# A change to a kernel

A Trainium2 kernel in raw Bass. Each change is traced through the code before it is run; then its result is given, and at the end why.

## The inputs

From the reference program:

~~~python
kernel_name = 'mk_seq_postln_d1_jaxref_r4_b7ea01'
_drawn_inputs = setup_inputs
def setup_inputs(seed: int=0):
    np.random.seed(seed)
    _w = jnp.asarray
    def _L0_attn_setup():
        import jax, jax.numpy as jnp
        import numpy as np
        key = jax.random.key(seed)
        k1, k2, k3 = jax.random.split(key, 3)
        B, S, D, N = (2, 512, 256, 16)
        H = D // N
        x = jax.random.normal(k1, (B, S, D), dtype=jnp.float32)
        W_qkv = jax.random.normal(k2, (N, D, 3 * H), dtype=jnp.float32) / np.sqrt(D).astype(np.float32)
        W_out = jax.random.normal(k3, (N, H, D), dtype=jnp.float32) / np.sqrt(D).astype(np.float32)
        return {'x': x, 'W_qkv': W_qkv, 'W_out': W_out}
    _L0_attn_in = _L0_attn_setup()
    def _L0_ffn_setup():
        import jax, jax.numpy as jnp
        import numpy as np
        B, S, D = (4, 512, 256)
        P = 9
        DM = D // 4
        EPS = 1e-05
        def _mix(x, mix_kernel):
            xp = jnp.pad(x, ((0, 0), (1, 1), (0, 0)))
            return mix_kernel[0] * xp[:, :-2] + mix_kernel[1] * xp[:, 1:-1] + mix_kernel[2] * xp[:, 2:]
        def _layernorm(h, gamma, beta):
            mu = jnp.mean(h, axis=-1, keepdims=True)
            var = jnp.var(h, axis=-1, keepdims=True)
            return (h - mu) * jax.lax.rsqrt(var + EPS) * gamma + beta
        key = jax.random.key(seed)
        ks = jax.random.split(key, 12)
        sc_in = 1.0 / np.sqrt(D)
        sc_mid = 1.0 / np.sqrt(DM)
        return {'x': jax.random.normal(ks[0], (B, S, D), dtype=jnp.float32), 'mix_kernel': jax.random.normal(ks[1], (3, D), dtype=jnp.float32) * 0.5, 'W1': jax.random.normal(ks[2], (P, D, DM), dtype=jnp.float32) * sc_in, 'b1': jnp.zeros((P, DM), dtype=jnp.float32), 'W2': jax.random.normal(ks[3], (P, DM, D), dtype=jnp.float32) * sc_mid, 'b2': jnp.zeros((P, D), dtype=jnp.float32), 'Wo1': jax.random.normal(ks[4], (D, DM), dtype=jnp.float32) * sc_in, 'bo1': jnp.zeros((DM,), dtype=jnp.float32), 'Wo2': jax.random.normal(ks[5], (DM, P), dtype=jnp.float32) * sc_mid, 'bo2': jnp.zeros((P,), dtype=jnp.float32), 'gamma': jnp.ones((D,), dtype=jnp.float32), 'beta': jnp.zeros((D,), dtype=jnp.float32)}
    _L0_ffn_in = _L0_ffn_setup()
    _d = {'L0_attn_x': _L0_attn_in['x'], 'L0_attn_W_qkv': _L0_attn_in['W_qkv'], 'L0_attn_W_out': _L0_attn_in['W_out'], 'L0_ffn_mix_kernel': _L0_ffn_in['mix_kernel'], 'L0_ffn_W1': _L0_ffn_in['W1'], 'L0_ffn_b1': _L0_ffn_in['b1'], 'L0_ffn_W2': _L0_ffn_in['W2'], 'L0_ffn_b2': _L0_ffn_in['b2'], 'L0_ffn_Wo1': _L0_ffn_in['Wo1'], 'L0_ffn_bo1': _L0_ffn_in['bo1'], 'L0_ffn_Wo2': _L0_ffn_in['Wo2'], 'L0_ffn_bo2': _L0_ffn_in['bo2'], 'L0_ffn_gamma': _L0_ffn_in['gamma'], 'L0_ffn_beta': _L0_ffn_in['beta']}
    _x0 = _d['L0_attn_x']
    _d['L0_attn_x'] = jax.random.normal(jax.random.fold_in(jax.random.key(seed), 1), (8, 1024, 256), dtype=_x0.dtype)
    del _x0
    return _d
def setup_inputs(seed=0):
    import zlib
    import numpy as np
    out = dict(_drawn_inputs(seed))
    spreads = {'L0_ffn_b1': (0.0, 0.1),
     'L0_ffn_b2': (0.0, 0.1),
     'L0_ffn_bo1': (0.0, 0.1),
     'L0_ffn_bo2': (0.0, 0.1),
     'L0_ffn_gamma': (1.0, 0.2),
     'L0_ffn_beta': (0.0, 0.1)}
    factors = {}
    for name, (base, spread) in spreads.items():
        noise = np.random.default_rng([zlib.crc32(name.encode()), seed]).standard_normal(out[name].shape)
        drawn = base * np.exp(spread * noise) if base else spread * noise
        out[name] = jnp.asarray(drawn.astype(out[name].dtype))
    for name, factor in factors.items():
        out[name] = (out[name] * factor).astype(out[name].dtype)
    return out
~~~

## The kernel

This version passes the check below. Parts that the changes do not touch are left out, as marked.

~~~python
from contextlib import ExitStack
import concourse.bass as bass
from concourse import mybir
ALU = mybir.AluOpType
ACT = mybir.ActivationFunctionType
AX_X = mybir.AxisListType.X
F32 = mybir.dt.float32
BF16 = mybir.dt.bfloat16
P = 128
BATCH, SEQ, D = 8, 1024, 256
HEADS, HD = 16, 16
KC = D // P
TILES = SEQ // P
CHUNK = 512
CHUNKS = SEQ // CHUNK
CT = CHUNK // P
QUAD = 4
QUADS = HEADS // QUAD
SLOTS = BATCH * QUADS
PARTS = 3
TERMS = [(0, 0), (0, 1), (0, 2), (1, 0), (1, 1), (2, 0)]
TROWS = len(TERMS) * HD
# ... lines 23 to 26 left out
VW = 28
# ... lines 28 to 30 left out
RUNS = 64
# ... lines 32 to 34 left out
PATHS, DM = 9, 64
WEIGHT_DMAS = 16 * (4 + 3 * KC + 2 * ((PATHS + 1) * DM // P - 1) + 5)
# ... lines 37 to 44 left out
RBANKS = 2
LOADS = 16 * (2 * len(TERMS) + 1)
AHEAD = 5
# ... lines 48 to 51 left out
    eng.affine_select(out=tile[:, :], in_=tile[:, :], compare_op=ALU.not_equal, fill=1.0,
                      base=0, pattern=[[-1, P]], channel_multiplier=1).then_inc(done, 1)
# ... lines 54 to 57 left out
def load_piece(sp, quads, qk_parts, v_rows, b, j, first, end):
    qs, ks, vq, loaded = quads
    for d in range(first, end):
        if d == 2 * len(TERMS):
            sp.dma_start(vblocks(vq)[:, j, :, :].rearrange("p t v -> p (t v)"), v_quads(v_rows, b)[j])\
                .then_inc(loaded[j], 16)
            return
        i = d // 2
        dst, r, part = ((qs, 0, TERMS[i][0]), (ks, HEADS * HD, TERMS[i][1]))[d % 2]
        r += j * QUAD * HD
        sp.dma_start(dst[i:TROWS:len(TERMS), j, :, :],
                     qk_parts[b, r:r + QUAD * HD, part, :].rearrange("(n h) s -> h n s", h=HD))\
            .then_inc(loaded[j], 16)
def load_quad(sp, quads, qk_parts, v_rows, b, j):
    load_piece(sp, quads, qk_parts, v_rows, b, j, 0, 2 * len(TERMS) + 1)
class Maxima:
    def __init__(self, nc, ctx, consts, quads):
        def sem(name):
            return ctx.enter_context(nc.semaphore(name))
        self.ident, self.ident16, self.mask16 = consts
        self.qs, self.ks = quads[0], quads[1]
# ... lines 79 to 109 left out
    def rows(self, pe, unit, j, i):
        heads, qt = UNITS[i]
        q = slice(qt * P, (qt + 1) * P)
        for mask, products in self.banks(unit, i):
            for k, (out, h, s) in enumerate(products):
                wide = out.shape[1]
# ... lines 116 to 127 left out
    def turn(self, pe, ps_x, e):
        pe.transpose(ps_x, self.mx[:, e, :, :].rearrange("p n t -> p (n t)"), self.ident[:, :])\
          .then_inc(self.max_t, 1)
# ... lines 131 to 143 left out
    def send(self, sp, t, j):
        sp.wait_ge(self.max_split, 4 * t + 4)
# ... lines 146 to 152 stand in the diff
        def pb(name, shape, dt):
            return ctx.enter_context(nc.psum_tensor(name, shape, dt))
        def sem(name):
# ... lines 156 to 161 stand in the diff
        wqk = sb("p_wqk", [P, KC, QKM, P], F32)
        x_rows = x_in[:, :, :].rearrange("p (c t) d -> p c t d", c=CHUNKS)
        x_t = sb("p_x_t", [P, CHUNKS, KC, CHUNK], F32)
        cuts = [0]
        for size in (CHUNKS * QKM * PARTS * CHUNK // 2, CHUNKS * QUADS * CT * QUAD * VW):
            cuts.append(cuts[-1] + size)
        parts, v_sb = (space[:, a:b] for a, b in zip(cuts, cuts[1:]))
        parts = parts.bitcast(BF16).rearrange("p (c m i q) -> p c m i q", c=CHUNKS, m=QKM, i=PARTS)
# ... lines 170 to 172 left out
        ps_qk = pb("p_ps_qk", [P, QKM, CHUNK], F32)
        ps_v = pb("p_ps_v", [P, 2, D], F32)
        ps_m = pb("p_ps_m", [P, RBANKS, CHUNK], F32)
        ps_x = ps_m[0:QUAD * TILES, 1, 0:P]
        def ahead(b, c, s):
# ... lines 178 to 184 stand in the diff
        x_loaded = [sem(f"p_x_loaded{c}") for c in range(CHUNKS)]
        xt_made = sem("p_xt_made")
# ... lines 187 to 189 left out
        hi_done = sem("p_hi_done")
        rest_done = sem("p_rest_done")
# ... lines 192 to 209 stand in the diff
                        sp.wait_ge(lo_done, u * QKM + m + 1)
                        sp.dma_start(qk_parts[b, m * P:(m + 1) * P, :, c * CHUNK:(c + 1) * CHUNK],
                                     parts[:, c, m, :, :]).then_inc(parts_stored[c], 16)
                    sp.wait_ge(v_kept, 2 * u + 2)
                    half = CT * QUAD * VW
                    sp.dma_start(v_quads(v_rows, b)[:, :, c * half:(c + 1) * half].rearrange("j p x -> p j x"),
                                 v_sb[:, c, :, :, :].rearrange("p j t v -> p j (t v)"))\
                        .then_inc(v_stored[c], 16)
                PLAN = {(2, 0): (0, 0, 3), (2, 1): (0, 3, 6), (3, 0): (0, 6, 9), (3, 1): (0, 9, 13),
                        (4, 0): (1, 0, 3), (4, 1): (1, 3, 6), (5, 0): (1, 6, 9), (5, 1): (1, 9, 13),
# ... lines 220 to 237 stand in the diff
                    sp.wait_ge(parts_stored[c], 16 * QKM)
# ... lines 239 to 259 stand in the diff
                        pool.wait_ge(parts_stored[c], 16 * QKM * b)
                        for m in range(QKM):
                            pool.wait_ge(mid_done, u * QKM + m + 1)
# ... lines 263 to 269 stand in the diff
                for c in range(CHUNKS):
                    dve.memset(v_sb[:, c, :, :, :].rearrange("p j t (n v) -> p (j t) n v", v=HD)
# ... lines 272 to 282 stand in the diff
                        def unit(s):
                            if ahead(b, c, s):
                                v, i = ahead(b, c, s)
                                maxima.take(dve, ps_m[:, :, :], v, v, i)
                                if v and i == TURN:
                                    maxima.split(dve, ps_x, 0)
                        def remain(m):
                            if not isinstance(u, int) or u:
                                dve.wait_ge(lo_done, (u - 1) * QKM + m + 1)
                            dve.wait_ge(hi_done, u * QKM + m + 1)
# ... lines 293 to 299 left out
                        unit(3)
                        unit(4)
                        unit(5)
                        remain(2)
# ... lines 304 to 309 stand in the diff
                for b in range(AHEAD, BATCH):
                    turn(b)
            @block.scalar
            def _(act):
# ... lines 314 to 319 stand in the diff
                def middle(u, c, m):
                    act.wait_ge(rest_done, u * QKM + m + 1)
                    act.activation(parts[:, c, m, 1, :], rest[:, m, :], ACT.Copy).then_inc(mid_done, 1)
                def keep_v(u, c, r):
                    act.wait_ge(v_made, 2 * u + r + 1)
                    for k in range(2):
                        kept = act.activation(
                            v_sb[:, c, :, 2 * r:2 * r + 2, (3 * k + 1) * HD:(3 * k + 3) * HD],
                            ps_v[:, :, :].rearrange("p t (j k v) -> p j t k v", j=QUADS, k=2)[:, :, :, k, :],
                            ACT.Copy)
                    kept.then_inc(v_kept, 1)
                def turn(b, last):
# ... lines 332 to 337 stand in the diff
                            middle(u - 1, 1 - c, QKM - 1)
                        act.wait_ge(parts_stored[c], 16 * QKM * b)
                        high(u, c, 0)
                        high(u, c, 1)
# ... lines 342 to 366 stand in the diff
                        pe.wait_ge(xt_kept, KC * (b * CHUNKS + c) + k)
                    for t in range(CT):
                        ins = pe.transpose(ps_t[:, t * P:(t + 1) * P],
                                           x_rows[:, c, t, k * P:(k + 1) * P], ident[:, :])
                    ins.then_inc(xt_made, 1)
# ... lines 372 to 377 stand in the diff
                        pe.wait_ge(loaded[1], LOADS)
                    if v and i == TURN:
                        maxima.turn(pe, ps_x, 0)
                    if v and i == TURN + 1:
                        pe.wait_ge(maxima.max_split, 2)
                    maxima.rows(pe, ps_m[:, :, :], v, i)
                def turn(b, end):
                    for c in range(CHUNKS):
                        u = b * CHUNKS + c
                        ahead_of = (b, c + 1) if c + 1 < CHUNKS else None if end else (b + 1, 0)
                        def unit(s):
                            if ahead(b, c, s):
                                rows(*ahead(b, c, s))
# ... lines 391 to 396 stand in the diff
                            last.then_inc(qk_made, 1)
                        def values(r):
                            if not isinstance(u, int) or u or r:
                                pe.wait_ge(v_kept, 2 * u + r)
                            for t in range(2):
                                for k in range(KC):
                                    s = (2 * r + t) * P
                                    last = pe.matmul(ps_v[:, t, :].rearrange("p (n h) -> p n h", h=HD),
# ... lines 405 to 410 stand in the diff
                        pe.wait_ge(xt_kept, KC * (u + 1))
                        product(0)
                        unit(1)
                        product(1)
# ... lines 415 to 429 stand in the diff
                with pe.Fori(1, AHEAD) as b:
                    turn(b, False)
                for b in range(AHEAD, BATCH):
                    turn(b, b == BATCH - 1)
class Residual:
    def __init__(self, nc, ctx, inputs, x, heads_out):
        def sb(name, shape):
            return ctx.enter_context(nc.sbuf_tensor(name, shape, F32))
        def sem(name):
            return ctx.enter_context(nc.semaphore(name))
        self.x_in, self.a_in, _ = inputs
# ... lines 441 to 445 left out
        self.wsum = sb("a_wsum", [P, HD])
        self.sums = sb("a_sums", [P, P])
        self.inv = sb("a_inv", [P, 2, P])
        self.inv_in = sb("a_inv_in", [P, HEADS, TILES, QI])
        self.in_loaded = sem("a_in_loaded")
        self.aw_sb = sb("a_aw_sb", [P, TILES, D])
# ... lines 452 to 528 left out
class Head:
    def __init__(self, nc, ctx):
        def sb(name, shape):
            return ctx.enter_context(nc.sbuf_tensor(name, shape, F32))
        def sem(name):
            return ctx.enter_context(nc.semaphore(name))
        sizes = [TILES * D, TILES * D, KC * (SEQ + 2), KC * SEQ, KC * SEQ]
        self.space = sb("h_space", [P, sum(sizes)])
# ... lines 537 to 550 left out
        self.const_made = sem("f_head_const")
# ... lines 552 to 556 left out
        self.xt_made = sem("f_xt_made")
# ... lines 558 to 564 left out
    def constants(self, pool):
        pool.memset(self.half[:, :], -0.5).then_inc(self.const_made, 1)
        for k in range(KC):
            pool.memset(self.x1_t[:, k, 0:SEQ + 2:SEQ + 1], 0.0).then_inc(self.const_made, 1)
# ... lines 569 to 574 left out
    def normalize(self, dve):
# ... lines 576 to 585 left out
        dve.tensor_scalar(self.ve_a[:, :], self.mv_a[:, :, 1], EPS, None, ALU.add).then_inc(self.ve_done, 1)
# ... lines 587 to 592 left out
    def transposes(self, pe, bank, g, k, ident):
# ... lines 594 to 596 left out
        ins.then_inc(self.xt_made, 1)
    def mix(self, dve, banks, mixk):
        for g in range(CHUNKS):
            for k in range(KC):
                dve.wait_ge(self.xt_made, KC * g + k + 1)
                dve.tensor_copy(self.x1_t[:, k, 1 + g * CHUNK:1 + (g + 1) * CHUNK], banks[KC * g + k])\
                   .then_inc(self.xt_kept, 1)
        for k in range(KC):
# ... lines 605 to 608 left out
            dve.scalar_tensor_tensor(out=self.mixa[:, k, :], in0=self.x1_t[:, k, 1:SEQ + 1],
                                     scalar=mixk[:, 1, k:k + 1], in1=self.mixa[:, k, :],
                                     op0=ALU.mult, op1=ALU.add).then_inc(self.chain, 1)
            dve.wait_ge(self.chain, 3 + k)
# ... lines 613 to 619 stand in the diff
        def pb(name, shape, dt):
            return ctx.enter_context(nc.psum_tensor(name, shape, dt))
        def sem(name):
# ... lines 623 to 629 stand in the diff
        COLS = [len(heads) * ((qt + 1) * P + P) for heads, qt in UNITS]
        WIDTHS = [160 + min(CHUNK, (c + 1) * CHUNK - kt * P) for c, kt in STEPS]
        ENDS = []
        for st in range(NST):
            due = sum(COLS) * sum(WIDTHS[:st + 1]) // sum(WIDTHS)
            ENDS.append(sum(sum(COLS[:i + 1]) <= due for i in range(NU)))
        SHARE = [range(a, b) for a, b in zip([0] + ENDS, ENDS)]
        PB = 3
# ... lines 638 to 645 stand in the diff
        ps_x = ps_m[0:QUAD * TILES, TURN % 2, 1, 0:P]
        scores = sem("a_scores")
        exps = [sem(f"a_exps{e}") for e in range(2)]
# ... lines 649 to 659 stand in the diff
            return [i for i, a in zip(share, at) if a == g]
        def step_shape(st):
# ... lines 662 to 664 left out
        with nc.Block() as block:
            @block.sync
            def _(sp):
                def turn(b, last):
                    for j in range(QUADS):
                        t = QUADS * b + j
                        later = not (isinstance(b, int) and b == 0)
                        if later or j:
                            before, jb = (b, j - 1) if j else (b - 1, QUADS - 1)
                            if not (last and j):
                                sp.wait_ge(pv_done, NST * t)
                                load_quad(sp, quads, qk_parts, v_rows, before + 1, jb)
                            residual.send_out(sp, before, jb)
                        if not (last and j == QUADS - 1):
                            maxima.send(sp, t + 1, (j + 1) % QUADS)
                        if later and j == 1:
                            residual.load_sums(sp, b - 1)
                            if not (isinstance(b, int) and b == 1):
                                residual.store_sum(sp, b - 2)
                            residual.load_inputs(sp, b - 1)
                            if last:
                                head.load(sp, residual)
# ... lines 687 to 692 stand in the diff
                    turn(b, False)
# ... lines 694 to 710 stand in the diff
                        for st, (c, kt) in enumerate(STEPS):
                            if kt < c * CT:
                                continue
                            pool.wait_ge(exps[1], 2 * (NST * t + st + 1))
                            pool.sem_inc(mask_turn, 1)
                            tile = probs[:, st % PB, :, 0:P]
                            pool.affine_select(out=tile, in_=tile, compare_op=ALU.is_ge, fill=0.0, base=0,
                                               pattern=[[0, QUAD], [1, P]], channel_multiplier=-1)\
                                .then_inc(masked, 1)
                            if st == CT - 1 and j == QUADS - 1 and not (isinstance(b, int) and b == 0):
# ... lines 721 to 726 stand in the diff
                turn(1, False)
                with pool.Fori(2, BATCH - 1) as b:
# ... lines 729 to 731 left out
            def _(act):
                def keep_o(t, e, c, gone):
# ... lines 734 to 736 left out
                    runs = CHUNK // RUNS
# ... lines 738 to 744 left out
                def turn(b):
                    for j in range(QUADS):
                        t = QUADS * b + j
                        for st, (c, kt) in enumerate(STEPS):
                            off, width = step_shape(st)
                            if st >= PB or not (isinstance(t, int) and t == 0):
                                act.wait_ge(pv_done, NST * t + st - PB + 1)
                            for h in range(QUAD):
                                n = QUAD * st + h
                                act.wait_ge(scores, QUAD * NST * t + n + 1)
                                act.activation(probs[:, st % PB, h, 0:width], ps_s[:, n % BANKS, 0:width],
                                               ACT.Exp, scale=SCALE).then_inc(exps[h % 2], 1)
                            if st == 0 and not (isinstance(t, int) and t == 0):
# ... lines 758 to 766 stand in the diff
                keep_o(SLOTS - 1, (QUADS - 1) % 2, 1, sent_before(BATCH - 1, QUADS - 1))
            @block.vector
            def _(dve):
                def turn(b, last):
                    for j in range(QUADS):
                        t = QUADS * b + j
                        more = not (last and j + 2 >= QUADS)
                        after = not (last and j == QUADS - 1)
                        later = not (isinstance(b, int) and b == 0)
                        for st in range(NST):
                            if more:
                                for i in SHARE[st]:
                                    maxima.take(dve, ps_m[:, i % 2, :, :], t + 2, j % 2, i)
                                    if i == TURN:
                                        maxima.split(dve, ps_x, t + 1)
                            elif after and st == 0:
                                maxima.split(dve, ps_x, t + 1)
# ... lines 784 to 792 stand in the diff
                head.normalize(dve)
                head.mix(dve, [ps_m[:, i // RBANKS, i % RBANKS, :] for i in range(CHUNKS * KC)], mixk)
            @block.tensor
            def _(pe):
                def rows(v, j, i):
                    pe.wait_ge(maxima.rows_max, NU * v + i - 1)
                    if i == TURN + 2:
                        pe.wait_ge(maxima.max_split, 4 * v - 2)
# ... lines 801 to 813 stand in the diff
                    pe.wait_ge(exps[1], 2 * (NST * t + st + 1))
                    if kt >= c * CT:
# ... lines 816 to 824 left out
                def turn(b, last):
                    for j in range(QUADS):
# ... lines 827 to 831 left out
                        pe.wait_ge(maxima.max_sent, 16 * PARTS * (t + 1))
                        if more:
                            pe.wait_ge(loaded[jm], LOADS * (b + 1 + (j + 2) // QUADS))
                        for st, (c, kt) in enumerate(STEPS):
# ... lines 836 to 847 left out
                            if st == 1 and after and not more:
                                pe.wait_ge(maxima.rows_max, NU * SLOTS)
# ... lines 850 to 864 left out
def feed_stage(nc, residual, head, weights, w_loaded, out):
    with ExitStack() as ctx:
        def sb(name, shape, dt):
            return ctx.enter_context(nc.sbuf_tensor(name, shape, dt))
        def pb(name, shape, dt):
            return ctx.enter_context(nc.psum_tensor(name, shape, dt))
        def sem(name):
            return ctx.enter_context(nc.semaphore(name))
        w1_sb, w2_sb, wo2_sb, bias, mixk, row = weights
        PATHS, DM = w1_sb.shape[2] - 1, w1_sb.shape[3]
# ... lines 875 to 877 left out
        ones = sb("f_ones", [P, P], F32)
# ... lines 879 to 909 left out
        ps_o = pb("f_ps_o", [P, 2, 2, D], F32)
# ... lines 911 to 913 left out
        const_done = sem("f_const_done")
# ... lines 915 to 924 left out
        xt_made = head.xt_made
# ... lines 926 to 942 left out
        stored = sem("f_stored")
# ... lines 944 to 963 left out
                def turn(b, e, last):
                    if not isinstance(b, int) or b + 2 < BATCH:
                        sp.wait_ge(x1_done, CHUNKS * (b + 1))
                        load_aw(b + 2, e)
                    if not (isinstance(b, int) and b == 0):
                        for c in range(CHUNKS):
                            store(b - 1, c)
# ... lines 971 to 1019 left out
                def turn(b, e, last):
                    first = isinstance(b, int) and b == 0
                    for c in range(CHUNKS):
                        n = CHUNKS * b + c
                        if not first:
                            finish(norms(b, c, last))
                        if c == 0 and not last:
                            scale_a(1 if first else norms(b, c, last) + 2)
                        if c:
                            add_beta(n - 1, e, 0)
                        elif not first:
                            add_beta(n - 1, 1 - e, 1)
# ... lines 1032 to 1315 left out
    HANDED.update(x=x, w_qkv=w_qkv)
# ... lines 1317 to 1320 left out
    HANDED.update(qk_parts=qk_parts, v_rows=v_rows, load_weights=load_weights)
def feed(nc, division, inputs, load_in, weights, w_loaded, out):
    w1_sb, w2_sb, wo2_sb, bias, mixk, wout_sb, row = weights
    x, w_qkv, qk_parts, v_rows, load_weights = \
        (HANDED[k] for k in ("x", "w_qkv", "qk_parts", "v_rows", "load_weights"))
    with ExitStack() as ctx:
        residual = Residual(nc, ctx, inputs, x, division.heads_out)
        head = Head(nc, ctx)
        with ExitStack() as inner:
            def sb(name, shape, dt):
                return inner.enter_context(nc.sbuf_tensor(name, shape, dt))
# ... lines 1332 to 1334 left out
            qs = sb("s_qs", [P, QUADS, QUAD, SEQ], BF16)
            ks = sb("s_ks", [P, QUADS, QUAD, SEQ], BF16)
# ... lines 1337 to 1345 stand in the diff
        'L0_ffn_gamma', 'L0_ffn_beta']
def layer(nc, x, w_qkv, w_out, mix_kernel, w1, b1, w2, b2, wo1, bo1, wo2, bo2, gamma, beta, out):
    qk_parts = nc.dram_tensor("qk_parts", (BATCH, 2 * HEADS * HD, PARTS, SEQ), BF16).ap()
    v_rows = nc.dram_tensor("v_rows", (BATCH, TILES, P, HEADS * VW), F32).ap()
    inv_rows = nc.dram_tensor("inv_rows", (QUAD, SEQ), F32).ap()
    heads_out = nc.dram_tensor("heads_out", (BATCH, SEQ, D), F32).ap()
    PATHS, _, DM = w1.shape
# ... lines 1353 to 1355 left out
    with ExitStack() as ctx:
        def sb(name, shape, dt, stack=ctx):
            return stack.enter_context(nc.sbuf_tensor(name, shape, dt))
# ... lines 1359 to 1362 left out
        mixk = sb("f_mixk", [P, 3, KC], F32)
        wout_sb = sb("f_wout", [P, HEADS * HD // P, D], F32)
        row = sb("f_row", [1, 2 * D + PATHS], F32)
        x_in = sb("f_x_in", [P, TILES, D], F32)
        a_in = sb("f_a_in", [P, TILES, D], F32)
        w_loaded = ctx.enter_context(nc.semaphore("f_w_loaded"))
        in_loaded = ctx.enter_context(nc.semaphore("f_in_loaded"))
        def load_in(sp, b):
            sp.dma_start(x_in[:, :, :], x[b].rearrange("(t p) d -> p t d", p=P)).then_inc(in_loaded, 16)
            sp.dma_start(a_in[:, :, :], heads_out[b].rearrange("(t p) d -> p t d", p=P)).then_inc(in_loaded, 16)
        def load_weights(sp):
            sp.dma_start(wout_sb[:, :, :], w_out.rearrange("(a n) h d -> (n h) a d", n=P // HD))\
                .then_inc(w_loaded, 16)
            for i, v in enumerate((gamma, beta)):
                sp.dma_start(row[:, i * D:(i + 1) * D], v.rearrange("(a d) -> a d", a=1)).then_inc(w_loaded, 16)
            sp.dma_start(row[:, 2 * D:2 * D + PATHS], bo2.rearrange("(a d) -> a d", a=1)).then_inc(w_loaded, 16)
            for k in range(KC):
                rows = slice(k * P, (k + 1) * P)
                sp.dma_start(w1_sb[:, k, 0:PATHS, :], w1[:, rows, :].rearrange("p d m -> d p m"))\
                    .then_inc(w_loaded, 16)
                sp.dma_start(w1_sb[:, k, PATHS, :], wo1[rows, :]).then_inc(w_loaded, 16)
                sp.dma_start(mixk[:, :, k], mix_kernel[:, rows].rearrange("t d -> d t"),
                             allow_slow_non_contiguous=True).then_inc(w_loaded, 16)
            for m in range(LAST):
                sp.dma_start(w2_sb[:, m, :], w2[2 * m:2 * m + 2].rearrange("q m d -> (q m) d"))\
                    .then_inc(w_loaded, 16)
                sp.dma_start(bias[:, m:m + 1],
                             b1[2 * m:2 * m + 2].rearrange("q (m o) -> (q m) o", o=1)).then_inc(w_loaded, 16)
            sp.dma_start(w2_sb[0:DM, LAST, :], w2[PATHS - 1]).then_inc(w_loaded, 16)
            sp.dma_start(w2_sb[DM:X2, LAST, :], b2).then_inc(w_loaded, 16)
# ... lines 1393 to 1396 left out
        with ExitStack() as inner:
# ... lines 1398 to 1401 left out
            ks = sb("a_ks", [P, QUADS, QUAD, SEQ], BF16, inner)
            vq = sb("a_vq", [P, QUADS, TILES, QUAD, VW], F32, inner)
            loaded = [inner.enter_context(nc.semaphore(f"a_loaded{j}")) for j in range(QUADS)]
# ... lines 1405 to 1423 left out
~~~

## The check

Each version is built for the chip and then run in the instruction-level simulator with its race detector on. The run must end, and the outputs must be finite and agree with the reference within bounds. A version can fail by a data race, a semaphore race, a deadlock, NaN or inf, wrong values, a read of memory that it has not written, or a refusal by the build. The simulator fills memory that was never written with NaN and refuses most reads of bytes that still belong to an earlier tile. The race detector takes semaphore waits and drains, with what follows from them, as order. Queue order serves between TensorE's matmuls and transposes, except in the row-tile case below; on another engine it does not order a compute instruction's write after an earlier compute instruction's read, whatever the distance. It also counts as data races, when nothing orders them, two engines on one PSUM bank and 32-partition quadrant, reads included; two matmuls from different row tiles of one tiling mode into one bank and quadrant; and two Pool instructions in which different Q7 cores both read or both write the same 16 partitions, the cores being counted from each operand's start partition. A wait on an engine's compute instruction covers its earlier compute instructions. Most reads of SBUF or PSUM bytes last written under another tensor's name are refused, padding included.

## Change 1, to the kernel above

~~~diff
--- before.py
+++ after.py
@@ -146,7 +146,8 @@
         for i in range(PARTS):
             sp.dma_start(self.qs[TROWS + i:TROWS + i + 1, j, :, :].rearrange("o n (t q) -> o (n t) q", q=P),
                          self.mrow[:, i, :]).then_inc(self.max_sent, 16)
-def project_stage(nc, x, w_qkv, qk_parts, v_rows, maxima, load_weights, x_in, space, consts, quads):
+def project_stage(nc, x, w_qkv, qk_parts, v_rows, residual, maxima, weights, stored, head, x_in,
+                  consts, quads):
     with ExitStack() as ctx:
         def sb(name, shape, dt):
             return ctx.enter_context(nc.sbuf_tensor(name, shape, dt))
@@ -156,6 +157,11 @@
             return ctx.enter_context(nc.semaphore(name))
         ident, ident16, mask16 = consts
         ks, vq, loaded = quads[1:]
+        wout, load_weights, weights_loaded = weights
+        parts_stored, v_stored = stored
+        space = head.space
+        ones = residual.aw_sb[:, 0, 0:P]
+        wide = residual.inv_in[:, :, 0, :]
         QKM = 2 * HEADS * HD // P
         HPC = P // HD
         w = sb("p_w", [P, KC, HEADS, 3 * HD], F32)
@@ -178,7 +184,7 @@
             k = (CHUNKS * (b - AHEAD) + c) * STEPS_IN + s if isinstance(b, int) else -1
             return divmod(k, NU) if 0 <= k < 2 * NU else None
         w_loaded = sem("p_w_loaded")
-        w_packed = sem("p_w_packed")
+        w_packed = [sem(f"p_w_packed{c}") for c in range(KC)]
         ident_done = sem("p_ident_done")
         const_done = sem("p_const_done")
         ones_done = sem("p_ones_done")
@@ -192,18 +198,20 @@
         mid_done = sem("p_mid_done")
         lo_done = sem("p_lo_done")
         v_kept = sem("p_v_kept")
-        parts_stored = [sem(f"p_parts_stored{c}") for c in range(CHUNKS)]
-        v_stored = [sem(f"p_v_stored{c}") for c in range(CHUNKS)]
+        sum_ones = sem("p_sum_ones")
+        wsum_made = sem("p_wsum_made")
+        wsum_kept = sem("p_wsum_kept")
+        wsum_cut = sem("p_wsum_cut")
+        def pack(copy, qk, c):
+            return copy(wqk[:, c, qk * QKM // 2:(qk + 1) * QKM // 2, :].rearrange("p m (n h) -> p (m n) h", h=HD),
+                        w[:, c, :, qk * HD:(qk + 1) * HD])
+        def load_x(eng, b, c):
+            eng.dma_start(x_rows[:, c, :, :],
+                          x[b].rearrange("(t p) d -> p t d", p=P)[:, c * CT:(c + 1) * CT, :])\
+               .then_inc(x_loaded[c], 16)
         with nc.Block() as block:
             @block.sync
             def _(sp):
-                for c in range(KC):
-                    sp.dma_start(w[:, c, :, :], w_qkv[:, c * P:(c + 1) * P, :].rearrange("n p e -> p n e"))\
-                        .then_inc(w_loaded, 16)
-                def load_x(b, c):
-                    sp.dma_start(x_rows[:, c, :, :],
-                                 x[b].rearrange("(t p) d -> p t d", p=P)[:, c * CT:(c + 1) * CT, :])\
-                        .then_inc(x_loaded[c], 16)
                 def store(b, c):
                     u = b * CHUNKS + c
                     for m in range(QKM):
@@ -220,18 +228,19 @@
                         (6, 1): (2, 0, 4), (7, 0): (2, 4, 8), (7, 1): (2, 8, 13)}
                 def turn(b, last):
                     for c in range(CHUNKS):
-                        if not last:
-                            sp.wait_ge(xt_made, 2 * (b * CHUNKS + c) + 2)
-                            load_x(b + 1, c)
+                        if (b, c) == (BATCH - 1, CHUNKS - 1):
+                            load_piece(sp, quads, qk_parts, v_rows, 0, *PLAN[b, c])
                         store(b, c)
-                        if (b, c) in PLAN:
+                        if (b, c) in PLAN and (b, c) != (BATCH - 1, CHUNKS - 1):
                             load_piece(sp, quads, qk_parts, v_rows, 0, *PLAN[b, c])
-                        if (b, c) == (6, 0):
-                            load_weights(sp)
                         if (b, c) == (6, 1):
                             maxima.send(sp, 0, 0)
-                for c in range(CHUNKS):
-                    load_x(0, c)
+                load_x(sp, 0, 0)
+                for c in range(KC):
+                    sp.dma_start(w[:, c, :, :], w_qkv[:, c * P:(c + 1) * P, :].rearrange("n p e -> p n e"))\
+                        .then_inc(w_loaded, 16)
+                load_x(sp, 0, 1)
+                load_weights(sp)
                 turn(0, False)
                 turn(1, False)
                 for c in range(CHUNKS):
@@ -239,21 +248,26 @@
                     sp.wait_ge(v_stored[c], 16)
                 for b in range(2, BATCH):
                     turn(b, b == BATCH - 1)
-                for c in range(CHUNKS):
-                    sp.wait_ge(parts_stored[c], 16 * QKM * BATCH)
-                    sp.wait_ge(v_stored[c], 16 * BATCH)
             @block.gpsimd
             def _(pool):
                 identity(pool, ident, ident_done)
                 pool.memset(mask16[:, :, :], 0.0).then_inc(const_done, 1)
-                for j in range(QUADS):
-                    pool.wait_ge(const_done, 1 + j)
-                    pool.memset(ks[TROWS:P, j, :, :], 1.0).then_inc(const_done, 1)
-                pool.wait_ge(const_done, 1 + QUADS)
+                pool.wait_ge(const_done, 1)
                 pool.affine_select(out=mask16[:, :, :], in_=mask16[:, :, :], compare_op=ALU.is_ge, fill=NEG,
                                    base=0, pattern=[[0, QUAD], [-1, P]], channel_multiplier=1).then_inc(const_done, 1)
                 pool.wait_ge(ident_done, 2)
                 pool.tensor_copy(ident16[:, :], ident[:, :]).then_inc(const_done, 1)
+                pool.memset(ones, 1.0).then_inc(sum_ones, 1)
+                def cut():
+                    runs = P // HEADS
+                    pool.wait_ge(wsum_kept, 1)
+                    pool.affine_select(out=wide, in_=wide, compare_op=ALU.is_ge, fill=0.0,
+                                       base=0, pattern=[[-runs, HEADS], [0, HD]], channel_multiplier=1)\
+                        .then_inc(wsum_cut, 1)
+                    pool.wait_ge(wsum_cut, 1)
+                    pool.affine_select(out=wide, in_=wide, compare_op=ALU.is_ge, fill=0.0,
+                                       base=runs - 1, pattern=[[runs, HEADS], [0, HD]], channel_multiplier=-1)\
+                        .then_inc(wsum_cut, 1)
                 def turn(b):
                     for c in range(CHUNKS):
                         u = b * CHUNKS + c
@@ -263,7 +277,10 @@
                             pool.tensor_tensor(parts[:, c, m, 2, :], rest[:, m, :], parts[:, c, m, 1, :],
                                                ALU.subtract).then_inc(lo_done, 1)
                 turn(0)
-                with pool.Fori(1, BATCH) as b:
+                with pool.Fori(1, AHEAD) as b:
+                    turn(b)
+                cut()
+                for b in range(AHEAD, BATCH):
                     turn(b)
             @block.vector
             def _(dve):
@@ -272,11 +289,7 @@
                                [:, :, 0:VBLOCKS:3, :], 1.0).then_inc(ones_done, 1)
                 dve.wait_ge(w_loaded, 16 * KC)
                 for qk in range(2):
-                    for c in range(KC):
-                        dve.tensor_copy(
-                            wqk[:, c, qk * QKM // 2:(qk + 1) * QKM // 2, :]
-                            .rearrange("p m (n h) -> p (m n) h", h=HD),
-                            w[:, c, :, qk * HD:(qk + 1) * HD]).then_inc(w_packed, 1)
+                    pack(dve.tensor_copy, qk, 0).then_inc(w_packed[0], 1)
                 def turn(b):
                     for c in range(CHUNKS):
                         u = b * CHUNKS + c
@@ -304,6 +317,12 @@
                         unit(6)
                         unit(7)
                         remain(3)
+                        if isinstance(b, int) and b == 0:
+                            for j in range(2 * c, 2 * c + 2):
+                                dve.memset(ks[TROWS:P, j, :, :], 1.0)
+                        if isinstance(b, int) and (b, c) == (AHEAD, 0):
+                            dve.wait_ge(wsum_cut, 2)
+                            dve.tensor_reduce(residual.wsum[:, :], wide.rearrange("p n i -> p i n"), AX_X, ALU.add)
                 turn(0)
                 with dve.Fori(1, AHEAD) as b:
                     turn(b)
@@ -314,6 +333,8 @@
                 def keep_x(b, c, k):
                     act.wait_ge(xt_made, KC * (b * CHUNKS + c) + k + 1)
                     act.activation(x_t[:, c, k, :], ps_t[:, :], ACT.Copy).then_inc(xt_kept, 1)
+                    if k == KC - 1 and not (isinstance(b, int) and b == BATCH - 1):
+                        load_x(act, b + 1, c)
                 def high(u, c, m):
                     act.wait_ge(qk_made, u * QKM + m + 1)
                     act.activation(parts[:, c, m, 0, :], ps_qk[:, m, :], ACT.Copy).then_inc(hi_done, 1)
@@ -332,6 +353,10 @@
                     for c in range(CHUNKS):
                         u = b * CHUNKS + c
                         ahead_of = (b, c + 1) if c + 1 < CHUNKS else None if last else (b + 1, 0)
+                        if isinstance(b, int) and (b, c) == (AHEAD, 0):
+                            act.wait_ge(wsum_made, 1)
+                            act.activation(wide, ps_m[:, 0, 0:D].rearrange("p (n i) -> p n i", i=HD), ACT.Copy)\
+                               .then_inc(wsum_kept, 1)
                         if ahead_of:
                             keep_x(*ahead_of, 0)
                         if not isinstance(u, int) or u:
@@ -342,25 +367,37 @@
                         middle(u, c, 0)
                         if ahead_of:
                             keep_x(*ahead_of, 1)
+                        else:
+                            high(u, c, 2)
                         middle(u, c, 1)
-                        act.wait_ge(v_stored[c], 16 * b)
-                        keep_v(u, c, 0)
-                        high(u, c, 2)
-                        keep_v(u, c, 1)
-                        middle(u, c, 2)
-                        high(u, c, 3)
+                        if ahead_of:
+                            act.wait_ge(v_stored[c], 16 * b)
+                            keep_v(u, c, 0)
+                            high(u, c, 2)
+                            keep_v(u, c, 1)
+                            middle(u, c, 2)
+                            high(u, c, 3)
+                        else:
+                            high(u, c, 3)
+                            middle(u, c, 2)
+                            act.wait_ge(v_stored[c], 16 * b)
+                            keep_v(u, c, 0)
+                            middle(u, c, 3)
+                            keep_v(u, c, 1)
                 for k in range(KC):
                     keep_x(0, 0, k)
+                act.wait_ge(w_loaded, 16 * KC)
+                for qk in range(2):
+                    pack(lambda to, of: act.activation(to, of, ACT.Copy), qk, 1).then_inc(w_packed[1], 1)
                 act.wait_ge(ones_done, CHUNKS)
                 turn(0, False)
-                with act.Fori(1, BATCH - 1) as b:
+                with act.Fori(1, AHEAD) as b:
                     turn(b, False)
-                turn(BATCH - 1, True)
-                middle(BATCH * CHUNKS - 1, CHUNKS - 1, QKM - 1)
+                for b in range(AHEAD, BATCH):
+                    turn(b, b == BATCH - 1)
             @block.tensor
             def _(pe):
                 pe.wait_ge(ident_done, 2)
-                pe.wait_ge(w_packed, 2 * KC)
                 def transposes(b, c, k):
                     pe.wait_ge(x_loaded[c], 16 * b + 16)
                     if not isinstance(b, int) or b or c or k:
@@ -372,6 +409,7 @@
                 def rows(v, i):
                     if not v and not i:
                         pe.wait_ge(loaded[0], LOADS)
+                        pe.wait_ge(wsum_kept, 1)
                     else:
                         pe.wait_ge(maxima.rows_max, NU * v + i)
                     if v and i == 0:
@@ -391,6 +429,9 @@
                         def product(m):
                             if not isinstance(u, int) or u:
                                 pe.wait_ge(rest_done, (u - 1) * QKM + m + 1)
+                            elif m % (QKM // 2) == 0:
+                                for k in range(KC):
+                                    pe.wait_ge(w_packed[k], 1 + m // (QKM // 2))
                             for k in range(KC):
                                 last = pe.matmul(ps_qk[:, m, :], wqk[:, k, m, :], x_t[:, c, k, :],
                                                  start=(k == 0), stop=(k == KC - 1))
@@ -405,6 +446,8 @@
                                                      x_t[:, c, k, s:s + P], w[:, k, :, 2 * HD:3 * HD],
                                                      start=(k == 0), stop=(k == KC - 1))
                             last.then_inc(v_made, 1)
+                        if isinstance(b, int) and (b, c) == (AHEAD, 0):
+                            output_sums()
                         if ahead_of:
                             transposes(*ahead_of, 0)
                         unit(0)
@@ -415,15 +458,28 @@
                         unit(2)
                         if ahead_of:
                             transposes(*ahead_of, 1)
-                        unit(3)
-                        values(0)
-                        unit(4)
-                        product(2)
-                        unit(5)
-                        values(1)
-                        unit(6)
-                        product(3)
-                        unit(7)
+                            unit(3)
+                            values(0)
+                            unit(4)
+                            product(2)
+                            unit(5)
+                            values(1)
+                            unit(6)
+                            product(3)
+                            unit(7)
+                        else:
+                            unit(3)
+                            product(2)
+                            product(3)
+                            values(0)
+                            values(1)
+                def output_sums():
+                    pe.wait_ge(weights_loaded, WEIGHT_DMAS)
+                    pe.wait_ge(sum_ones, 1)
+                    WC = HEADS * HD // P
+                    for a in range(WC):
+                        last_mm = pe.matmul(ps_m[:, 0, 0:D], ones, wout[:, a, :], start=(a == 0), stop=(a == WC - 1))
+                    last_mm.then_inc(wsum_made, 1)
                 for k in range(KC):
                     transposes(0, 0, k)
                 turn(0, False)
@@ -613,7 +669,7 @@
             dve.scalar_tensor_tensor(out=self.xm[:, k, :], in0=self.x1_t[:, k, 2:SEQ + 2],
                                      scalar=mixk[:, 2, k:k + 1], in1=self.mixa[:, k, :],
                                      op0=ALU.mult, op1=ALU.add).then_inc(self.xm_done, 1)
-def attend_stage(nc, qk_parts, v_rows, residual, maxima, head, mixk, weights, consts, quads):
+def attend_stage(nc, qk_parts, v_rows, residual, maxima, head, mixk, stored, consts, quads):
     with ExitStack() as ctx:
         def sb(name, shape, dt):
             return ctx.enter_context(nc.sbuf_tensor(name, shape, dt))
@@ -623,7 +679,6 @@
             return ctx.enter_context(nc.semaphore(name))
         ident, ident16, mask16 = consts
         qs, ks, vq, loaded = quads
-        wout, w_loaded = weights
         o_sb, o_kept, out_sent = residual.o_sb, residual.o_kept, residual.out_sent
         STEPS = [(c, kt) for c in range(CHUNKS) for kt in range(CT * (c + 1))]
         NST = len(STEPS)
@@ -638,8 +693,6 @@
         BANKS = 3
         assert NU % 2 == 0 and QUAD * NST % BANKS == 0
         probs = sb("a_probs", [P, PB, QUAD, CHUNK], F32)
-        ones = residual.aw_sb[:, 0, 0:P]
-        wide = residual.inv_in[:, :, 0, :]
         ps_s = pb("a_ps_s", [P, BANKS, CHUNK], F32)
         ps_m = pb("a_ps_m", [P, 2, RBANKS, CHUNK], F32)
         ps_o = pb("a_ps_o", [P, CHUNK], F32)
@@ -649,11 +702,6 @@
         mask_turn = sem("a_mask_turn")
         masked = sem("a_masked")
         pv_done = sem("a_pv_done")
-        sum_ones = sem("a_sum_ones")
-        wsum_made = sem("a_wsum_made")
-        wsum_kept = sem("a_wsum_kept")
-        wsum_cut = sem("a_wsum_cut")
-        wsum_done = sem("a_wsum_done")
         def part(share, g):
             n = len(share)
             at = sorted(([2, 4, 2, 4, 1, 4] + n * [4])[:n])
@@ -687,6 +735,9 @@
                         if later and j == 2:
                             residual.spread_inv(sp, b - 1)
                 load_quad(sp, quads, qk_parts, v_rows, 0, QUADS - 1)
+                for c in range(CHUNKS):
+                    sp.wait_ge(stored[0][c], 16 * BATCH * 2 * HEADS * HD // P)
+                    sp.wait_ge(stored[1][c], 16 * BATCH)
                 turn(0, False)
                 turn(1, False)
                 with sp.Fori(2, BATCH - 1) as b:
@@ -694,17 +745,6 @@
                 turn(BATCH - 1, True)
             @block.gpsimd
             def _(pool):
-                pool.memset(ones, 1.0).then_inc(sum_ones, 1)
-                head.constants(pool)
-                runs = P // HEADS
-                pool.wait_ge(wsum_kept, 1)
-                pool.affine_select(out=wide, in_=wide, compare_op=ALU.is_ge, fill=0.0,
-                                   base=0, pattern=[[-runs, HEADS], [0, HD]], channel_multiplier=1)\
-                    .then_inc(wsum_cut, 1)
-                pool.wait_ge(wsum_cut, 1)
-                pool.affine_select(out=wide, in_=wide, compare_op=ALU.is_ge, fill=0.0,
-                                   base=runs - 1, pattern=[[runs, HEADS], [0, HD]], channel_multiplier=-1)\
-                    .then_inc(wsum_cut, 1)
                 def turn(b, last):
                     for j in range(QUADS):
                         t = QUADS * b + j
@@ -721,6 +761,11 @@
                                 residual.add_tiles(pool, b - 1, PIECE[0])
                             if st == CT - 1 and j == 0 and not (isinstance(b, int) and b < 2):
                                 residual.add_tiles(pool, b - 2, PIECE[1])
+                            if st == CT - 1 and j == QUADS - 3 and last:
+                                for e in range(CHUNKS):
+                                    pool.wait_ge(stored[0][e], 16 * BATCH * 2 * HEADS * HD // P)
+                                    pool.wait_ge(stored[1][e], 16 * BATCH)
+                                head.constants(pool)
                             if st == CT - 1 and j == QUADS - 2 and last:
                                 head.scale(pool)
                 turn(0, False)
@@ -758,9 +803,6 @@
                                 keep_o(t - 1, (j - 1) % 2, 1, sent_before(*((b, j - 1) if j else (b - 1, QUADS - 1))))
                             if st == CT:
                                 keep_o(t, j % 2, 0, sent_before(b, j))
-                act.wait_ge(wsum_made, 1)
-                act.activation(wide, ps_o[:, 0:D].rearrange("p (n i) -> p n i", i=HD), ACT.Copy)\
-                   .then_inc(wsum_kept, 1)
                 turn(0)
                 with act.Fori(1, BATCH) as b:
                     turn(b)
@@ -784,9 +826,6 @@
                             if later and j == 2 and st == 0:
                                 residual.invert(dve, b - 1)
                 turn(0, False)
-                dve.wait_ge(wsum_cut, 2)
-                dve.tensor_reduce(residual.wsum[:, :], wide.rearrange("p n i -> p i n"), AX_X, ALU.add)\
-                   .then_inc(wsum_done, 1)
                 with dve.Fori(1, BATCH - 1) as b:
                     turn(b, False)
                 turn(BATCH - 1, True)
@@ -801,13 +840,6 @@
                     if i == TURN:
                         maxima.turn(pe, ps_x, (j + 1) % 2)
                     maxima.rows(pe, ps_m[:, i % 2, :, :], j, i)
-                pe.wait_ge(w_loaded, WEIGHT_DMAS)
-                pe.wait_ge(sum_ones, 1)
-                WC = HEADS * HD // P
-                for a in range(WC):
-                    last_mm = pe.matmul(ps_o[:, 0:D], ones, wout[:, a, :], start=(a == 0), stop=(a == WC - 1))
-                last_mm.then_inc(wsum_made, 1)
-                pe.wait_ge(wsum_kept, 1)
                 def products(t, j, st):
                     c, kt = STEPS[st]
                     off, width = step_shape(st)
@@ -1337,9 +1369,12 @@
             vq = sb("s_vq", [P, QUADS, TILES, QUAD, VW], F32)
             loaded = [inner.enter_context(nc.semaphore(f"s_loaded{j}")) for j in range(QUADS)]
             consts, quads = (ident, ident16, mask16), (qs, ks, vq, loaded)
+            stored = [[inner.enter_context(nc.semaphore(f"s_{n}_stored{c}")) for c in range(CHUNKS)]
+                      for n in ("parts", "v")]
             maxima = Maxima(nc, inner, consts, quads)
-            project_stage(nc, x, w_qkv, qk_parts, v_rows, maxima, load_weights, inputs[0], head.space, consts, quads)
-            attend_stage(nc, qk_parts, v_rows, residual, maxima, head, mixk, (wout_sb, w_loaded), consts, quads)
+            project_stage(nc, x, w_qkv, qk_parts, v_rows, residual, maxima,
+                          (wout_sb, load_weights, w_loaded), stored, head, inputs[0], consts, quads)
+            attend_stage(nc, qk_parts, v_rows, residual, maxima, head, mixk, stored, consts, quads)
         feed_stage(nc, residual, head, (w1_sb, w2_sb, wo2_sb, bias, mixk, row), w_loaded, out)
 _INS = ['L0_attn_x', 'L0_attn_W_qkv', 'L0_attn_W_out', 'L0_ffn_mix_kernel', 'L0_ffn_W1', 'L0_ffn_b1',
         'L0_ffn_W2', 'L0_ffn_b2', 'L0_ffn_Wo1', 'L0_ffn_bo1', 'L0_ffn_Wo2', 'L0_ffn_bo2',
~~~

### Trace

1. Hunks in order.
- Signature: `space`, `ones` (in `aw_sb`) and `wide` (in `inv_in`) now come through `head` and `residual`.
- `w_packed` becomes two semaphores. `parts_stored` and `v_stored` come from outside. `wsum_*` move in.
- `pack` and `load_x` become helpers.
- SP: later x loads leave it, `load_weights` moves to the start, the last piece precedes the last store, and the final waits go.
- Pool: the `ks` memsets go, the `ones` memset and `cut()` come in, and the Fori ends at AHEAD.
- DVE: packs c=0 only, memsets `ks`, reduces `wide`.
- ACT: issues x loads, packs c=1, copies `wide`, and takes a new order in the last chunk.
- PE: new `w_packed` waits, `output_sums` into `ps_m` bank 0, new last-chunk order.
- Attend: sums removed, stored waits added on SP and Pool, `head.constants` moved to the last batch. Caller adds the `stored` semaphores.

2. Can `load_x(act, b + 1, c)` overwrite rows still being transposed? `keep_x` with k=1 has waited `xt_made >= KC*(2b+c)+2`. For (0,0) that is 2, both transposes of chunk 0; for (0,1) it is 4; for (6,1) it is 28. PE reached those after waiting `x_loaded[c] >= 16*b+16`, so the previous load is fully counted before the next is issued, although the first came from SP. The loads are (1,0) before turn 0, (1,1) and (2,0) in turn 0, and at Fori b=4 they are (5,1) and (6,0). `keep_x(7,0,1)` and `keep_x(7,1,1)` load nothing. Every chunk is loaded once. ACT may issue DMAs. The register index resembles `load_quad` in the attend Fori.

3. Does the startup cycle? PE's first transposes, k=0, need only `ident_done` and `x_loaded[0]`; those of k=1 also need ACT's `keep_x(0,0,0)`. ACT does both `keep_x(0,0,k)`, then waits `w_loaded >= 32`, the total of two DMAs. DVE waits for the same total. No consumer of packed weights precedes `product(0)`, so nothing loops.

4. Are the packed halves complete when read? `w_packed[0]` and `w_packed[1]` each reach 1 after qk=0 (m 0,1) and 2 after qk=1 (m 2,3). At u=0, `product(0)` waits 1 on both and `product(2)` waits 2 on both. `product(1)` uses the first half. `values(0)` reads `w` after `product(1)`, and `w_packed >= 1` carries each packer's own wait on both w DMAs. Shapes are [128,16,16] on both sides of each F32 copy, legal in SBUF on ACT.

5. The `ks` memset has no increment. DVE writes partitions 96..127, j 0,1 at (0,0) and j 2,3 at (0,1). The DMAs target rows `i:TROWS:6`, below 96. PE's first row unit is at (5,0). By then PE has waited `rest_done` for later DVE instructions in turns 1 to 4, which covers the memsets. Start partition 96 is a quadrant start.

6. `const_done` now totals 3 instead of 7. Its printed wait on Pool is 1, met by the mask memset, so the select after it is ordered. The Pool constants are also ahead of every `lo_done`, which DVE waits before the `rest_done` values that PE needs, so PE sees `mask16` and `ident16` complete.

7. `output_sums` at (5,0): `ones` is covered by `sum_ones`, and `wout` by the whole `WEIGHT_DMAS` total on `weights_loaded`. The product is 256 fp32 columns in one bank. Could ACT's read of bank 0 meet another PE write? Nothing uses `ps_m` before unit 0, because `ahead` returns None for the Fori and for k<0. `rows(0,0)` waits `wsum_kept >= 1`. The transposes between target `ps_t`.

8. Could `wsum_*` deadlock? ACT at (5,0) waits `wsum_made`; PE issues it at the top of (5,0), needing nothing from ACT's turn 5. ACT copies, then does `middle(9, 1, 3)`. Pool needs that to finish turn 4, and then runs `cut()`, whose `wsum_kept` is already met. DVE waits `wsum_cut >= 2` only after `remain(3)` of u=10, hence after ACT high 3. Its `lo_done` waits for u=9 come from Pool before the cut. Pool turn 5 needs, for u=10, mids whose rest results DVE has already issued. It drains.

9. `cut()` orders its selects by `wsum_kept` and `wsum_cut 1`. DVE reads `wide` after 2. `wsum` carries no increment, but its first consumer is in the attend block. `wsum_done` had no printed waiter. The `aw_sb` and `inv_in` DMAs also come in attend, beyond the block end.

10. Last chunk, u=15. Does dropping PE units 4..7 desert DVE's `unit(4..7)`? `ahead(7,1,s)` gives k = 5*STEPS_IN+s, and the definitions of STEPS_IN and UNITS are left out. Eight unit calls per chunk suggest STEPS_IN=8, so k=40..47. Two 512-column banks per unit give 1, 1, 2, 2, 4, 4, 4, 4 units over qt, so NU=22 and 2*NU=44. Then s=0..3 exist and 4..7 are None on both engines. This is inferred; under it the counts match.

11. ACT order there: high 0, high 1, middle 0, high 2, middle 1, high 3, middle 2, `keep_v` 0, middle 3, `keep_v` 1. PE order: products 0..3, then values 0,1. `product(2)` and `product(3)` need `rest_done` of u=14, whose last middle ACT did at the start. `high(3)` needs only `product(3)`. `values(1)` waits `v_kept >= 31`, given by `keep_v` 0 without PE's help. The `hi_done` and `mid_done` orders stay 0..3, so each count names the same m. Middle 3 is in the branch, replacing the removed tail call. No cycle.

12. Last stores are now in flight at the end of project. They read `parts` and `v_sb`, which lie in `head.space` and outlive the stage, and their semaphores live in `inner`. Attend's SP first loads batch 0, which earlier waits at 64 and 16 cover. It then waits 16*8*512//128 = 512 = 16*4*8, and 128, before loading batches 1 on. The moved piece reads batch 0 while batch 7 is written; the rows are disjoint.

13. Who first writes `head.space` in attend? `head.load` on SP follows its waits. `head.constants` on Pool at j=1 of the last batch waits for the same totals. `head.scale` at j=2 follows on Pool. DVE's `normalize` and `mix` waits are partly left out; `const_made` still gets its increments, and waiting for scale's result would cover the constants too. Removed wait on weights: DVE's `mixk` read is still reached through PE's weight wait, ACT, Pool and `wsum_cut` in project.

14. `load_weights` at the start writes tensors allocated outside, and no printed early instruction touches them. Earlier x loads reach only `x_in`. SBUF does not grow.

15. No fault appears. The riskiest new access is the late write into `head.space` over in-flight stores, closed by `pool.wait_ge(stored[0][e], ...)` with its `stored[1]` partner and by SP's waits. The remaining doubt is the inferred unit count and the unprinted `const_made` waits. The forecast is a pass.

Verdict before the run: it passes the check (chance of passing: 85 in 100).

### Result

The version passed the check. It also gave the right result on a Trainium2 chip.

## Why change 1 passed

A near version failed with a data race:

~~~text
RaceCondition: Single-core race (core 0)
WRITE(h_space) without proper synchronization with prior op READ(h_space) that updates s_parts_stored1 to 480, but this WRITE only waited on s_parts_stored1 >= 448. The prior op is SDMA packets on HWDGE queue of SP (qSPDynamicHW) engines 0,1,2,3,4,5,6,7,8,9,10,11,12,13,14,15 (#145 on engine 0).
Prior Instruction I-279 :  SP DMACopy wait:S[p_lo_done]>=62 out=[dt.bfloat16@qk_parts_set+11403776:[[1024, 384], [1, 1], [1, 512]]] in=[dt.bfloat16@h_space_set+7680:[[20488, 128], [512, 3], [1, 512]]] queue=qSPDynamicHW mode=Copy oob_is_err=True cce_op=AluOpType.bypass single_packet=False ant_dge_precooked=False  update:S[s_parts_stored1]+=16
[cut]
~~~

From that version to this one:

~~~diff
--- before.py
+++ after.py
@@ -746,5 +746,4 @@
             @block.gpsimd
             def _(pool):
-                head.constants(pool)
                 def turn(b, last):
                     for j in range(QUADS):
@@ -763,4 +762,9 @@
                             if st == CT - 1 and j == 0 and not (isinstance(b, int) and b < 2):
                                 residual.add_tiles(pool, b - 2, PIECE[1])
+                            if st == CT - 1 and j == QUADS - 3 and last:
+                                for e in range(CHUNKS):
+                                    pool.wait_ge(stored[0][e], 16 * BATCH * 2 * HEADS * HD // P)
+                                    pool.wait_ge(stored[1][e], 16 * BATCH)
+                                head.constants(pool)
                             if st == CT - 1 and j == QUADS - 2 and last:
                                 head.scale(pool)
~~~

The change lets project end with its last stores in flight: it drops SP's final waits on `parts_stored` and `v_stored`. `parts` is cut from `head.space`, so the next writer of `h_space` must be ordered after those stores. The most exposed one is `head.constants(pool)`. It is kept right by `pool.wait_ge(stored[0][e], 16 * BATCH * 2 * HEADS * HD // P)`, 512, and `pool.wait_ge(stored[1][e], 16 * BATCH)`, 128, both in the last batch at `j == QUADS - 3`, that is j = 1.

The near version called `head.constants(pool)` first in attend's Pool program, without those waits. The message names the SP copy that waits for `p_lo_done` 62: u = 15, m = 1, the second of the last chunk's four stores, raising the count to 480. The write had waited only for 448, which is 16·4·7, Pool's own wait in project for batch 7. The message cuts off the write; it is likely the zero memset of `x1_t`, since the copy reads floats 3840 to 4607 of each row and `x1_t` would start at 4096 if laid out in the order of `sizes`.

The kernel before the change also called it near the start of attend's Pool program, right after the memset of `ones`, but project's SP had waited for the full totals before that. The rule comes from the message; the DMA page agrees that only the full increment means a transfer has finished.

The trace in hindsight. The forecast was right. Step 13 decided it, with step 12: it found `head.constants` as a writer of `head.space` and closed it by the full-total waits. One step is false in part. Step 11 says `v_kept >= 31` is "given by `keep_v` 0 without PE's help"; `keep_v(15, 1, 0)` waits for `v_made` 31, which PE's `values(0)` gives. That comes before `values(1)`, so there is still no cycle. Step 10 rests on a guess: STEPS_IN and UNITS are left out, so NU = 22 is inferred. Step 13 leaves part of the `const_made` waits unseen. The pass settles for the simulator that neither doubt hides a failure; the correct chip result agrees but does not prove the ordering.

To carry over. When a change removes a stage's final waits on DMA stores, find the next stage's first writers of the stores' source buffer and check that each waits for the final total, or is ordered after a wait for it, including the last batch, rather than the count left from an earlier reuse wait.
